# A change to a kernel

A Trainium2 kernel in raw Bass. Each change is traced through the code before it is run; then its result is given, and at the end why.

## The inputs

From the reference program:

~~~python
kernel_name = 'mk_adaln_d1_jaxref_r8_9a4510'
~~~

The reference program's inputs, by name, type and shape:

~~~text
L0_attn_x: float32 [8, 512, 128]
L0_attn_norm_w: float32 [128]
L0_attn_Wq: float32 [64, 128]
L0_attn_Wk: float32 [64, 128]
L0_attn_Wv: float32 [64, 128]
L0_attn_wi_w: float32 [1, 128]
L0_attn_wi_b: float32 [1]
L0_attn_wf_w: float32 [1, 128]
L0_attn_wf_b: float32 [1]
L0_attn_Wo: float32 [64, 128]
L0_attn_bo: float32 [64]
L0_attn_Wout: float32 [128, 64]
L0_ffn_Wr: float32 [128, 8]
L0_ffn_br: float32 [8]
L0_ffn_W1: float32 [8, 128, 256]
L0_ffn_b1: float32 [8, 256]
L0_ffn_W2: float32 [8, 256, 128]
L0_ffn_b2: float32 [8, 128]
L0_c: float32 [8, 128]
L0_wmod: float32 [128, 768]
~~~

## The kernel

This version passes the check below. Parts that the changes do not touch are left out, as marked.

~~~python
import concourse.bass as bass
from concourse import mybir
from contextlib import ExitStack
def adaln_mlstm_moe_kernel(
    nc: bass.Bass,
    x_in: bass.AP,
    norm_w: bass.AP,
    Wq: bass.AP,
    Wk: bass.AP,
    Wv: bass.AP,
    wi_w: bass.AP,
    wi_b: bass.AP,
    wf_w: bass.AP,
    wf_b: bass.AP,
    Wo: bass.AP,
    bo: bass.AP,
    Wout: bass.AP,
    Wr: bass.AP,
    br: bass.AP,
    W1: bass.AP,
    b1: bass.AP,
    W2: bass.AP,
# ... lines 23 to 26 left out
):
# ... lines 28 to 30 left out
    ALU = mybir.AluOpType
    ACT = mybir.ActivationFunctionType
    P = 128
    B, T, D = x_in.shape
    DH = Wq.shape[0]
    E = Wr.shape[1]
    FF = W1.shape[2]
    NT = T // P
    NU = FF // P
    N = E * NU
    LAG = 3
    NMOD = wmod.shape[1] // D
    LN_EPS, RMS_EPS = 1e-5, 1e-6
    SCALE = float(DH) ** -0.5
    FAR = 1e30
    NZ = DH + 2
    NVO = NZ + DH
    NS = DH + 1
    LO = 32
    GK = P
    R_C, R_B1, R_WI, R_WF, R_NORM, R_END = 0, B, B + E * NU, B + E * NU + 1, B + E * NU + 2, B + E * NU + 3
    WIDTH = [T - P * j for j in range(NT)]
    START = [sum(WIDTH[:j]) for j in range(NT)]
    NW = sum(WIDTH)
    CONSTS = 8 + E
    POOL_STEPS = (1, 8, 9, 10, 11, 12, 13, 14, 15)
    LAST_STEPS = (1, 4, 6, 8, 10, 12)
    CHUNKS = ((0, 1), (1, 2), (2, 4), (4, E))
    ctx = ExitStack()
    with ctx:
        def sb(name, shape, dt=fp32):
            return ctx.enter_context(nc.sbuf_tensor(name, shape, dt))
        def sem(name):
            return ctx.enter_context(nc.semaphore(name))
# ... lines 65 to 79 left out
        w2_raw = sb("w2_raw", [P, E, NU, D])
        b2_raw = sb("b2_raw", [GK, D])
# ... lines 82 to 101 left out
        b1_sel = sb("b1_sel", [P, N, LO + E])
# ... lines 103 to 110 left out
        gates_d = nc.dram_tensor("gates_d", [B, E * T], fp32).ap()
# ... lines 112 to 155 left out
        bank = [ctx.enter_context(nc.psum_tensor(f"bank{k}", [P, 512], fp32)) for k in range(8)]
        up_bank, gate_bank, y_bank = bank[0:4], bank[3], bank[4]
# ... lines 158 to 163 left out
        s_w1 = sem("s_w1")
        s_w2 = sem("s_w2")
        s_b2 = sem("s_b2")
        s_x0 = sem("s_x0")
# ... lines 168 to 184 left out
        s_mask0 = sem("s_mask0")
        s_b1 = sem("s_b1")
        s_b2w = sem("s_b2w")
        s_b2s = sem("s_b2s")
        s_b2z = sem("s_b2z")
        s_b2h = sem("s_b2h")
        s_b2l = sem("s_b2l")
        s_whi = sem("s_whi")
        s_wlo = sem("s_wlo")
        s_st = [sem(f"s_st{k}") for k in range(2)]
        s_mv = [sem(f"s_mv{k}") for k in range(2)]
        s_ve = [sem(f"s_ve{k}") for k in range(2)]
        s_rs = [sem(f"s_rs{k}") for k in range(2)]
        s_xc = [sem(f"s_xc{k}") for k in range(2)]
        s_xn = [sem(f"s_xn{k}") for k in range(2)]
        s_xT = sem("s_xT")
        s_hT = sem("s_hT")
# ... lines 202 to 265 left out
        def vzo(j, start, stop):
            o = j % 2 * NVO
            return (bA, bB)[j // 2][:, o + start:o + stop]
# ... lines 269 to 271 left out
        def row(ap, b):
            return ap[:, bass.ds(b * T, T)]
        def row2(ap, b):
            return ap[:, b % 2 * T:(b % 2 + 1) * T]
        def bcast(ap, n):
            return ap.unsqueeze(2).to_broadcast([ap.shape[0], ap.shape[1], n])
        def wait_apart(eng, of, value):
            eng.wait_ge(of, value)
        def pool_steps(live):
            return POOL_STEPS if live(N) else LAST_STEPS
        def los(n, by_pool, steps=POOL_STEPS):
            return sum(1 for m in range(n + 1) if (m % N in steps) == by_pool)
        def last_turns(body):
            body(B - 3, True, True, False, lambda n: True)
            body(B - 2, True, False, False, lambda n: True)
            body(B - 1, False, False, False, lambda n: n < N)
        @block.sync
        def _(sp):
            def load_x(b, n, of):
                sp.dma_start(x_all[:, b * T:(b + n) * T].rearrange("p (j d) -> p j d", j=n * NT),
                             x_v[b:b + n].rearrange("b p j d -> p b j d").rearrange("p b j d -> p (b j) d")).then_inc(of, 16)
# ... lines 293 to 304 left out
            sp.dma_start(w1_raw[:, :, :], W1.rearrange("e h f -> h e f")).then_inc(s_w1, 16)
            sp.dma_start(w2_raw[:, :, :, :].rearrange("f e u h -> f (e u) h"),
                         W2.rearrange("e (u f) h -> f (e u) h", f=P)).then_inc(s_w2, 16)
            sp.dma_start(b2_raw[0:E, :], b2).then_inc(s_b2, 16)
            sp.dma_start(b2_raw[LO:LO + E, :], b2).then_inc(s_b2, 16)
            load_x(2, B - 2, s_x_rest)
            def gates_out(b):
                sp.wait_ge(s_grow, b + 1)
                sp.dma_start(gates_d[b].rearrange("(e t) -> e t", e=E), gate_rows[:, :]).then_inc(s_gst, 16)
                if b >= 2:
                    sp.wait_ge(s_hg, (b - 1) * N)
                sp.wait_ge(s_gst, 16 * (b + 1))
                for k, (lo, hi) in enumerate(CHUNKS):
                    sp.dma_start(gate_bc[b % 2][:, lo:hi, :].rearrange("p e t -> p (e t)"),
                                 gates_d[b, lo * T:hi * T].partition_broadcast(P)).then_inc(s_gbc[k], 16)
# ... lines 320 to 328 left out
        def _(pool):
# ... lines 330 to 349 left out
            pool.wait_ge(s_const, CONSTS)
            def norm(k, b, first=False):
                wait_apart(pool, s_mv[k], b + 1)
                g.tensor_scalar(var_eps[k][:, :], mv[k][:, :, 1], LN_EPS, None, ALU.add).then_inc(s_ve[k], 1)
                if k == 0 and not first:
                    wait_apart(pool, s_xT, b)
                g.tensor_tensor(xn[k][:, :, :], row(x_all, b).rearrange("p (j d) -> p j d", j=NT),
                                bcast(mv[k][:, :, 0], D), ALU.subtract).then_inc(s_xc[k], 1)
                pool.wait_ge(s_ve[k], b + 1)
                g.tensor_tensor(rstd[k][:, :], var_eps[k][:, :], minus_half[:, :], ALU.pow).then_inc(s_rs[k], 1)
                pool.wait_ge(s_xc[k], b + 1)
                wait_apart(pool, s_rs[k], b + 1)
                g.tensor_tensor(xn[k][:, :, :], xn[k][:, :, :], bcast(rstd[k][:, :], D), ALU.mult).then_inc(s_xn[k], 1)
            def body(b, end, start, ahead, live):
                m1, m2 = b + 1, b + 2
                for t in range(LAG, N + LAG):
                    if t == 7 and end:
                        norm(1, m1)
                    if t == 8 and start:
                        pool.wait_ge(s_mse, m2 + 1)
                        g.tensor_tensor(rms[:, :], ms_eps[:, :], minus_half[:, :], ALU.pow).then_inc(s_rms, 1)
                    if t == 5 and ahead:
                        norm(0, b + 3)
                    if t == 10 and end:
                        pool.wait_ge(s_h2, m1 + 1)
                        pool.wait_ge(s_h2hi, m1 + 1)
                        g.tensor_tensor(row2(h2_lo, m1), h2T[:, :], row2(h2_hi, m1).bitcast(fp32), ALU.subtract).then_inc(s_h2lo, 1)
                    if live(t - 1) and (t - 1) % N in pool_steps(live):
                        k = (t - 1) % 4
                        pool.wait_ge(s_hghi, b * N + t)
                        g.tensor_tensor(hg_lo[k][:, :], hg[k][:, :], hg_hi[k][:, :].bitcast(fp32), ALU.subtract).then_inc(s_lo_pool, 1)
            norm(0, 0, first=True)
            g.memset(b1_sel[:, :, :], 0.0).then_inc(s_mask0, 1)
            g.memset(mask_e[:, :, :], 0.0).then_inc(s_mask0, 1)
            pool.wait_ge(s_mask0, 2)
            g.affine_select(out=mask_e[:, :, :], in_=mask_e[:, :, :], compare_op=ALU.not_equal, fill=1.0, base=0,
                            pattern=[[1, E], [0, NU], [-1, E]], channel_multiplier=0).then_inc(s_mask0, 1)
            body(-2, False, True, True, lambda n: False)
            body(-1, True, True, True, lambda n: n >= N)
            for b in range(B - 3):
                body(b, True, True, True, lambda n: True)
            last_turns(body)
        @block.scalar
        def _(act):
            a = nc.scalar
            act.dma_start(small_rows[R_WF:R_NORM, :], wf_w).then_inc(s_small, 16)
            act.dma_start(small_rows[R_NORM:R_END, :], norm_w.rearrange("(a n) -> a n", a=1)).then_inc(s_small, 16)
            act.dma_start(qk_raw[0:DH, :], Wq).then_inc(s_wqko, 16)
# ... lines 398 to 402 left out
            def weights(p, j):
                last = a.activation(ew[:, START[j]:START[j] + P], mb[:, j, :], ACT.Exp, bias=a_col[:, j:j + 1], scale=-1.0)
                if j < NT - 1:
                    last = a.activation(ew[:, START[j] + P:START[j] + WIDTH[j]], bB[:, P * (j + 1):T],
                                        ACT.Exp, bias=a_col[:, j:j + 1], scale=-1.0)
                last.then_inc(s_E, 1)
            def body(b, end, start, ahead, live, weights_hi=False):
                m1, m2 = b + 1, b + 2
                for t in range(LAG, N + LAG):
                    if t == 10 and end:
                        a.activation(row2(h2_hi, m1), bC[:, :], ACT.Identity, bias=mods[:, 3, bass.ds(m1, 1)],
                                     scale=mods[:, 4, bass.ds(m1, 1)]).then_inc(s_h2hi, 1)
                    if t == 7 and start:
                        act.wait_ge(s_qk, m2 + 1)
                        a.activation(kk[DH:2 * DH, :], bB[DH:2 * DH, :], ACT.Copy)
                        a.activation(qq[0:DH, :], bB[0:DH, :], ACT.Copy).then_inc(s_qkT, 1)
                    if live(t - 1):
                        k = (t - 1) % 4
                        act.wait_ge(s_hg, b * N + t)
                        a.activation(hg_hi[k][:, :], hg[k][:, :], ACT.Copy).then_inc(s_hghi, 1)
                    if weights_hi and t == 7:
                        act.wait_ge(s_w1, 16)
                        a.activation(w1_hi[:, :, :], w1_raw[:, :, :], ACT.Copy).then_inc(s_whi, 1)
                        act.wait_ge(s_w2, 16)
                        a.activation(w2_hi[:, :, :, :], w2_raw[:, :, :, :], ACT.Copy).then_inc(s_whi, 1)
                    if t == 4 and end:
                        act.wait_ge(s_hhT, m1 + 1)
                        a.activation(hhT[:, :], bB[0:DH, :], ACT.Copy).then_inc(s_hhc, 1)
                    if t == 5 and start:
                        act.wait_ge(s_xT, m2 + 1)
                        a.activation(hT[:, :], bA[:, :], ACT.Identity, bias=mods[:, 0, bass.ds(m2, 1)],
                                     scale=mods[:, 1, bass.ds(m2, 1)]).then_inc(s_hT, 1)
                    if t == 6 and start:
                        a.activation(sq[:, :], bA[:, :], ACT.Square, bias=mods[:, 0, bass.ds(m2, 1)],
                                     scale=mods[:, 1, bass.ds(m2, 1)]).then_inc(s_sq, 1)
                    if t == 8 and start:
                        a.activation(h_ga[:, :], hT[:, :], ACT.Copy, scale=mods[:, 2, bass.ds(m2, 1)]).then_inc(s_hga, 1)
                    if t == 9 and end:
                        act.wait_ge(s_x2T, m1 + 1)
                        a.activation(h2T[:, :], bC[:, :], ACT.Identity, bias=mods[:, 3, bass.ds(m1, 1)],
                                     scale=mods[:, 4, bass.ds(m1, 1)]).then_inc(s_h2, 1)
                    if t == 10 and start:
                        act.wait_ge(s_zo, m2 + 1)
                        a.activation(th[:, :, :], zo[:, :, :], ACT.Tanh, scale=0.5).then_inc(s_th, 1)
                    if t == 12 and end:
                        act.wait_ge(s_td, m1 + 1)
                        a.activation(top_e2[:, :], top_d[:, :], ACT.Exp).then_inc(s_te, 1)
                    if start and t in (14, 15, 16):
                        if t == 14:
                            act.wait_ge(s_mask, m2 + 1)
                        if t == 16:
                            weights(m2, 3)
                        weights(m2, t - 14)
                    if t == N - 2 and end:
                        act.wait_ge(s_gT, m1 + 1)
                        if m1 >= 1:
                            act.wait_ge(s_gst, 16 * m1)
                        a.activation(gate_rows[:, :], gate_bank[0:E, :], ACT.Copy).then_inc(s_grow, 1)
                        a.activation(row2(gateT, m1)[0:E, :], gate_bank[0:E, :], ACT.Copy).then_inc(s_ghi, 1)
                if live(N - 1):
                    act.wait_ge(s_dn, b * N + N)
                    a.activation(y_sb[:, :], y_bank[:, :], ACT.Copy, scale=mods[:, 5, bass.ds(b, 1)]).then_inc(s_ysb, 1)
            body(-2, False, True, True, lambda n: False, weights_hi=True)
            body(-1, True, True, True, lambda n: n >= N)
            for b in range(B - 3):
                body(b, True, True, True, lambda n: True)
            last_turns(body)
        @block.vector
        def _(dve):
            v = nc.vector
            def norm_stats(k, b):
                for j in range(NT):
                    last = v.bn_stats(stats[k][:, j, :], x_all[:, bass.ds(b * T + j * P, P)])
                last.then_inc(s_st[k], 1)
            def norm_aggr(k, b):
                wait_apart(dve, s_st[k], b + 1)
                for j in range(NT):
                    last = v.bn_aggr(mv[k][:, j, :], stats[k][:, j, :])
                last.then_inc(s_mv[k], 1)
            v.memset(gateT[:, :].bitcast(fp32), 0.0).then_inc(s_zero, 1)
            dve.wait_ge(s_colsT, 1)
            v.tensor_copy(cols[:, :], bank[0][:, 0:R_END]).then_inc(s_cols, 1)
            dve.wait_ge(s_tanhc, 1)
            v.scalar_tensor_tensor(silu_c[:, :], tanh_c[:, :], 1.0, cols[:, R_C:R_C + B], ALU.add, ALU.mult).then_inc(s_silu, 1)
            dve.wait_ge(s_x0, 16)
            norm_stats(0, 0)
            norm_aggr(0, 0)
            dve.wait_ge(s_wT, 1)
            nw = cols[:, R_NORM:R_NORM + 1]
            v.tensor_scalar(wqk[:, :], bank[1][:, 0:2 * DH], nw, SCALE, ALU.mult, ALU.mult)
            v.tensor_scalar(wvzo[:, 0:DH], bank[2][:, 0:DH], nw, None, ALU.mult)
            v.tensor_scalar(wvzo[:, DH:NZ], cols[:, R_WI:R_WF + 1], nw, None, ALU.mult)
            v.tensor_scalar(wvzo[:, NZ:NVO], bank[2][:, DH:2 * DH], nw, None, ALU.mult)
            v.tensor_copy(woutT[:, :], bank[3][0:DH, 0:D]).then_inc(s_proj, 1)
            dve.wait_ge(s_mod, 1)
            md = bank[4][:, 0:NMOD * B].rearrange("p (m b) -> p m b", m=NMOD)
            for m in (3, 0):
                v.tensor_scalar(mods[:, m, :], md[:, m, :], 0.5, None, ALU.mult)
                last = v.tensor_scalar(mods[:, m + 1, :], md[:, m + 1, :], 0.5, 1.0, ALU.mult, ALU.add)
            last.then_inc(s_mods, 1)
            for n, m in enumerate((2, 5)):
# ... lines 504 to 507 left out
            dve.wait_ge(s_dve0, 1)
            v.tensor_scalar(sign_g[:, :, :], sign_g[:, :, :], 2.0, -1.0, ALU.mult, ALU.add)
            v.tensor_tensor(mag_g[:, 0, :], mag_g[:, 0, :], mods[:, 2, :], ALU.max)
            v.tensor_tensor(mag_g[:, 1, :], mag_g[:, 1, :], mods[:, 5, :], ALU.max).then_inc(s_dve0, 1)
# ... lines 512 to 515 left out
            def row_diag():
                dve.wait_ge(s_dve0, 3)
                v.tensor_tensor(diag_ga[:, :, :], ident[:, :].unsqueeze(1).to_broadcast([P, B, D]),
                                bcast(mods[:, 2, :], D), ALU.mult).then_inc(s_diag, 1)
            def row_weights():
                dve.wait_ge(s_gab, 2)
                for n in range(2):
                    v.scalar_tensor_tensor(wout_ga[:, 4 * n:4 * n + 4, :],
                                           bank[n][0:DH, :].rearrange("p (b d) -> p b d", b=4), 0.5,
                                           woutT[:, :].unsqueeze(1).to_broadcast([DH, 4, D]),
                                           ALU.mult, ALU.mult).then_inc(s_wga, 1)
            def b1_parts():
                dve.wait_ge(s_mask0, 3)
                v.tensor_scalar(neg_b1[:, :], cols[:, R_B1:R_WI], -1.0, None, ALU.mult)
                for o in (0, LO):
                    last = v.tensor_tensor(b1_sel[:, :, o:o + E], mask_e[:, :, :], bcast(cols[:, R_B1:R_WI], E), ALU.mult)
                last.then_inc(s_b1, 1)
            def b2_parts():
                dve.wait_ge(s_b2w, 1)
                dve.wait_ge(s_b2, 32)
                for o in (0, LO):
                    last = v.tensor_tensor(b2_raw[o:o + E, :], b2_raw[o:o + E, :], bank[2][o:o + E, 0:D], ALU.add)
                last.then_inc(s_b2s, 1)
                v.memset(b2_hi[:, :].bitcast(fp32), 0.0)
                v.memset(b2_lo[:, :].bitcast(fp32), 0.0).then_inc(s_b2z, 1)
                dve.wait_ge(s_b2z, 1)
                dve.wait_ge(s_b2s, 1)
                v.tensor_copy(b2_hi[0:E, :], b2_raw[0:E, :])
                v.tensor_copy(b2_hi[LO:LO + E, :], b2_raw[LO:LO + E, :]).then_inc(s_b2h, 1)
                dve.wait_ge(s_b2h, 1)
                v.tensor_tensor(b2_lo[0:E, :], b2_raw[0:E, :], b2_hi[0:E, :].bitcast(fp32), ALU.subtract).then_inc(s_b2l, 1)
            def weights_lo(n, q):
                raw, hi, lo = ((w1_raw, w1_hi, w1_lo), (w2_raw, w2_hi, w2_lo))[n]
                dve.wait_ge(s_whi, n + 1)
                v.tensor_tensor(lo[:, 2 * q:2 * q + 2], raw[:, 2 * q:2 * q + 2], hi[:, 2 * q:2 * q + 2].bitcast(fp32),
                                ALU.subtract).then_inc(s_wlo, 1)
            def scores_times_weights(m, j):
                src = (bC[:, 0:T], bA[:, 0:WIDTH[1]], bC[:, 0:WIDTH[2]], bA[:, WIDTH[1]:T])[j]
                dve.wait_ge(s_E, m * NT + (1, 2, 4, 3)[j])
                dve.wait_ge(s_S, m * NT + (1, 3, 4, 3)[j])
                w = ew[:, START[j]:START[j] + WIDTH[j]]
                v.tensor_tensor(w, w, src, ALU.mult).then_inc(s_P, 1)
            def body(b, end, start, ahead, live, first=False):
                m1, m2 = b + 1, b + 2
                def middle(t):
                    if end:
                        if t == 3:
                            dve.wait_ge(s_den, m1 * 2 + 2)
                            v.reciprocal(rden[:, :], den[:, :]).then_inc(s_rd, 1)
                        if t == 6:
                            wait_apart(dve, s_x1, m1 + 1)
                            norm_stats(1, m1)
                        if t == 11:
                            dve.wait_ge(s_lgp, m1 + 1)
                            v.tensor_tensor(lg[:, :, :], bC[:, 0:NT * E].rearrange("p (j e) -> p j e", j=NT),
                                            br_bc[:, :].unsqueeze(1).to_broadcast([P, NT, E]), ALU.add).then_inc(s_lg, 1)
                        if t == 12:
                            dve.wait_ge(s_mx, m1 + 1)
                            v.tensor_tensor(top_d[:, :], mx[:, :, 1], mx[:, :, 0], ALU.subtract).then_inc(s_td, 1)
                            for j in range(NT):
                                last = v.max_index(ix[:, j, :], mx[:, j, :], lg[:, j, :])
                            last.then_inc(s_ix, 1)
                        if t == 13:
                            dve.wait_ge(s_te, m1 + 1)
                            v.tensor_scalar(top_s[:, :], top_e2[:, :], 1.0, None, ALU.add).then_inc(s_ts, 1)
                            dve.wait_ge(s_ix, m1 + 1)
                            v.tensor_tensor(gate_a[:, :, :], iota_b, ix[:, :, 0:1].to_broadcast([P, NT, E]), ALU.is_equal)
                            v.tensor_tensor(gate_b[:, :, :], iota_b, ix[:, :, 1:2].to_broadcast([P, NT, E]), ALU.is_equal)
                    if start:
                        if t == 7:
                            dve.wait_ge(s_qkT, m2 + 1)
                            v.tensor_tensor(kk[0:DH, :], bB[DH:2 * DH, :], kk[DH:2 * DH, :].bitcast(fp32), ALU.subtract)
                            v.tensor_tensor(qq[DH:2 * DH, :], bB[0:DH, :], qq[0:DH, :].bitcast(fp32), ALU.subtract).then_inc(s_kqlo, 1)
                        if t == 8:
                            v.tensor_copy(qz[DH:2 * DH, :], qq[0:DH, :]).then_inc(s_qz, 1)
                        if t == 9:
                            dve.wait_ge(s_rms, m2 + 1)
                            v.tensor_tensor(rms2[:, :], rms[:, :], rms[:, :], ALU.mult).then_inc(s_rms2, 1)
                            v.reciprocal(rms_inv[:, :], rms[:, :])
                            v.tensor_copy(vs[:, :, DH], rms[:, :])
                    if ahead and t == 4:
                        norm_stats(0, b + 3)
                def after(t):
                    if end:
                        if t == 3:
                            dve.wait_ge(s_rd, m1 + 1)
                            v.tensor_tensor(hh[:, :, :], uh[:, :, :], bcast(rden[:, :], DH), ALU.mult).then_inc(s_hh, 1)
                        if t == 5:
                            dve.wait_ge(s_x1p, m1 + 1)
                            v.tensor_tensor(row(x_all, m1), row(x_all, m1), bC[:, :], ALU.add).then_inc(s_x1, 1)
                        if t == 6:
                            norm_aggr(1, m1)
# ... lines 608 to 612 left out
                        if t == 13:
                            dve.wait_ge(s_ts, m1 + 1)
                            v.reciprocal(top_g[:, 0, :], top_s[:, :]).then_inc(s_g1, 1)
                    if end and t == 13:
                        dve.wait_ge(s_g1, m1 + 1)
                        v.tensor_tensor(top_g[:, 1, :], top_g[:, 0, :], top_e2[:, :], ALU.mult).then_inc(s_g2, 1)
# ... lines 619 to 621 left out
                        dve.wait_ge(s_gab2, m1 + 1)
                        v.tensor_tensor(gates[:, :, :], gate_a[:, :, :], gate_b[:, :, :], ALU.add).then_inc(s_gates, 1)
                    if start:
                        if t == 7:
                            dve.wait_ge(s_ms, m2 + 1)
                            v.tensor_scalar(ms_eps[:, :], bA[:, 0:NT], RMS_EPS, None, ALU.add).then_inc(s_mse, 1)
                        if t == 9:
                            dve.wait_ge(s_vz, m2 + 1)
                            for j in range(NT):
                                last = v.scalar_tensor_tensor(zo[:, j, :], vzo(j, NZ, NVO), rms[:, j:j + 1],
                                                              bo_bc[:, :], ALU.mult, ALU.add)
                            last.then_inc(s_zo, 1)
                            dve.wait_ge(s_vz, m2 + 1)
                            for j in range(NT):
                                last = v.scalar_tensor_tensor(zg[:, j, :], vzo(j, DH, NZ), rms[:, j:j + 1],
                                                              zb_bc[:, :], ALU.mult, ALU.add)
                            last.then_inc(s_z, 1)
                            wait_apart(dve, s_z, m2 + 1)
                            v.tensor_tensor_scan(zp[:, :], ones[:, 0:NT - 1], zg[:, 0:NT - 1, 1], 0.0, ALU.mult, ALU.add).then_inc(s_zp, 1)
                            dve.wait_ge(s_rms2, m2 + 1)
                            for h in range(2):
                                last = v.tensor_tensor(vs[:, 2 * h:2 * h + 2, 0:DH], vz[h][:, :, 0:DH],
                                                       bcast(rms2[:, 2 * h:2 * h + 2], DH), ALU.mult)
                            last.then_inc(s_v, 1)
                        if t == 11:
                            dve.wait_ge(s_F, m2 + 1)
                            v.tensor_tensor(a_col[:, :], zg[:, :, 0], bA[:, F0:F0 + NT], ALU.subtract).then_inc(s_a, 1)
                        if t == 12:
                            dve.wait_ge(s_aT, m2 + 1)
                            v.tensor_tensor_scan(m_row[0:1, :], bA[0:1, :], neg_row[0:1, :], -3e38, ALU.max, ALU.max).then_inc(s_M, 1)
                        if t == 13:
                            dve.wait_ge(s_Mb, m2 + 1)
                            v.tensor_tensor(mb[:, :, :], bB[:, :].rearrange("p (j t) -> p j t", j=NT),
                                            far[:, :].unsqueeze(1).to_broadcast([P, NT, P]), ALU.add).then_inc(s_mask, 1)
                        if t in (14, 15):
                            scores_times_weights(m2, t - 14)
                        if t == 16:
                            scores_times_weights(m2, 3)
                            scores_times_weights(m2, 2)
                    if ahead and t == 4:
                        if first:
                            dve.wait_ge(s_xn[0], 1)
                        norm_aggr(0, b + 3)
                for t in range(LAG, N + LAG):
                    if live(t):
                        n, k = t % N, t % 4
                        own = b if t < N else b + 1
                        if n in [NU * lo for lo, hi in CHUNKS]:
                            dve.wait_ge(s_gbc[[NU * lo for lo, hi in CHUNKS].index(n)], 16 * (own + 1))
                        dve.wait_ge(s_up, b * N + (t + 1))
                        v.scalar_tensor_tensor(hg[k][:, :], up_bank[n % 4][:, :], neg_b1[:, n:n + 1],
                                               gate_bc[own % 2][:, n // NU, :], ALU.max, ALU.mult).then_inc(s_hg, 1)
                    if t == N - 1 and end:
                        dve.wait_ge(s_ghi, m1 + 1)
                        v.tensor_tensor(row2(gateT, m1)[LO:LO + E, :], gate_rows[:, :],
                                        row2(gateT, m1)[0:E, :].bitcast(fp32), ALU.subtract).then_inc(s_glo, 1)
                    middle(t)
                    if live(t - 1) and (t - 1) % N not in pool_steps(live):
                        k = (t - 1) % 4
                        dve.wait_ge(s_hghi, b * N + t)
                        v.tensor_tensor(hg_lo[k][:, :], hg[k][:, :], hg_hi[k][:, :].bitcast(fp32), ALU.subtract).then_inc(s_lo_dve, 1)
                    after(t)
                    if first and t == 6:
                        row_diag()
                    if first and t == 17:
                        row_weights()
                    if first and t == 8:
                        b1_parts()
                    if first and t == 17:
                        b2_parts()
                    if first and t in (10, 11, 12, 13):
                        weights_lo(0, t - 10)
                    if end and not live(0) and t in (4, 8, 9, 10):
                        weights_lo(1, (4, 8, 9, 10).index(t))
                if start:
                    dve.wait_ge(s_pv, m2 + 1)
                    v.tensor_tensor(den[:, :], pv[:, :, DH], rms_inv[:, :], ALU.max).then_inc(s_den, 1)
                    dve.wait_ge(s_th, m2 + 1)
                    v.scalar_tensor_tensor(uh[:, :, :], th[:, :, :], 1.0, pv[:, :, 0:DH], ALU.add, ALU.mult)
                    dve.wait_ge(s_den, m2 * 2 + 1)
                    v.scalar_tensor_tensor(den[:, :], pv[:, :, DH], -1.0, den[:, :], ALU.mult, ALU.max).then_inc(s_den, 1)
                if live(N - 1):
                    dve.wait_ge(s_yT, b + 1)
                    v.tensor_tensor(row(x_all, b), row(x_all, b), bC[:, :], ALU.add).then_inc(s_o, 1)
            F0 = 8
            pv = bA[:, 0:NT * NS].rearrange("p (j n) -> p j n", j=NT)
            vz = [k[:, 0:2 * NVO].rearrange("p (j n) -> p j n", j=2) for k in (bA, bB)]
            iota_b = iota_e[:, :].unsqueeze(1).to_broadcast([P, NT, E])
            dve.wait_ge(s_bc, 80)
            dve.wait_ge(s_x_row1, 16)
            body(-2, False, True, True, lambda n: False, first=True)
            dve.wait_ge(s_x_rest, 16)
            body(-1, True, True, True, lambda n: n >= N)
            for b in range(B - 3):
                body(b, True, True, True, lambda n: True)
            last_turns(body)
        @block.tensor
        def _(pe):
            t_ = nc.tensor
            pe.wait_ge(s_const, 3)
            pe.wait_ge(s_small, 80)
            t_.transpose(bank[0][:, 0:R_END], small_rows[:, :], ident[0:R_END, 0:R_END]).then_inc(s_colsT, 1)
            pe.wait_ge(s_wqko, 48)
            pe.wait_ge(s_wvo, 32)
            t_.transpose(bank[1][:, 0:2 * DH], qk_raw[:, :], ident[:, :])
            t_.transpose(bank[2][:, 0:2 * DH], vo_raw[:, :], ident[:, :])
            t_.transpose(bank[3][0:DH, 0:D], wout_raw[:, :], ident[:, :]).then_inc(s_wT, 1)
            pe.wait_ge(s_silu, 1)
            pe.wait_ge(s_wmod, 16)
            for m in range(NMOD):
                last = t_.matmul(bank[4][:, m * B:(m + 1) * B], wmod_sb[:, m * D:(m + 1) * D], silu_c[:, :], start=True, stop=True)
            last.then_inc(s_mod, 1)
            pe.wait_ge(s_proj, 1)
            pe.wait_ge(s_const, CONSTS)
            def row_weights(n):
                pe.wait_ge(s_diag, 1)
                t_.matmul(bank[n][:, :], ones[:, :], diag_ga[:, 4 * n:4 * n + 4, :].rearrange("p b d -> p (b d)"),
                          start=True, stop=True).then_inc(s_gab, 1)
            def scores(j, dst):
                t_.matmul(dst, kk[:, j * P:(j + 1) * P], qq[:, j * P:T], start=True, stop=False)
                t_.matmul(dst, kk[:, j * P:(j + 1) * P], qz[:, j * P:T], start=False, stop=True).then_inc(s_S, 1)
            def chain(b, end, start, t):
                m1, m2 = b + 1, b + 2
                if end:
                    if t == 4:
                        pe.wait_ge(s_hga, m1 + 1)
                        pe.wait_ge(s_rd, m1 + 1)
                        for j in range(NT):
                            t_.matmul(bC[:, j * P:(j + 1) * P], h_ga[:, j * P:(j + 1) * P], ident[:, :], start=j == 0, stop=False,
                                      is_transpose=True, skip_group_check=True)
                        wait_apart(pe, s_hh, m1 + 1)
# ... lines 753 to 755 left out
                    if t == 5:
                        wait_apart(pe, s_hhc, m1 + 1)
                        wg = wout_ga[:, :, :].rearrange("p b d -> p (b d)")[:, bass.ds(m1 * D, D)]
                        for j in range(NT):
                            last = t_.matmul(bC[:, j * P:(j + 1) * P], hhT[:, j * P:(j + 1) * P], wg, start=False, stop=j == NT - 1,
                                             skip_group_check=True)
                        last.then_inc(s_x1p, 1)
                if start:
                    if t == 4:
                        pe.wait_ge(s_xn[0], m2 + 1)
                        if end:
                            pe.wait_ge(s_den, m1 * 2 + 2)
                        for j in range(NT):
# ... lines 769 to 773 left out
                    if t == 7:
# ... lines 775 to 777 left out
                        last.then_inc(s_ms, 1)
                if end:
                    if t == 9:
                        pe.wait_ge(s_xn[1], m1 + 1)
                        for j in range(NT):
                            last = t_.transpose(bC[:, j * P:(j + 1) * P], xn[1][:, j, :], ident[:, :])
                        last.then_inc(s_x2T, 1)
                if start:
                    if t == 11:
# ... lines 787 to 789 left out
                        F = bA[:, F0:F0 + NT]
                        t_.matmul(F, tri[:, :], zg[:, :, 1], start=True, stop=False, skip_group_check=True)
                        pe.wait_ge(s_zp, m2 + 1)
                        t_.matmul(F[:, 1:NT], ones[:, :], zp[:, :], start=False, stop=True, skip_group_check=True).then_inc(s_F, 1)
                    if t == 12:
                        pe.wait_ge(s_a, m2 + 1)
                        for j in range(NT):
                            last = t_.transpose(bA[0:1, j * P:(j + 1) * P], a_col[:, j:j + 1], ident[:, :])
                        last.then_inc(s_aT, 1)
                        if end:
                            pe.wait_ge(s_lg, m1 + 1)
                        pe.wait_ge(s_qz, m2 + 1)
# ... lines 802 to 813 left out
                        pe.wait_ge(s_P, m2 * NT + NT)
                        for q in range(NT):
                            for j in range(q + 1):
                                o = START[j] + (q - j) * P
                                last = t_.matmul(bA[:, q * NS:(q + 1) * NS], ew[:, o:o + P], vs[:, j, :], start=j == 0, stop=j == q)
                        last.then_inc(s_pv, 1)
            def keep_busy(n):
                for _ in range(n):
                    t_.matmul(bank[3][:, 0:P], ident[:, :], ones[:, :], start=True, stop=True)
            def body(b, end, start, ahead, live, first=False, opening=False):
                for t in range(LAG, N + LAG):
                    if first and t > LAG or opening and t < N - 1:
                        keep_busy(2)
                    if opening and t == 5:
                        pe.wait_ge(s_wga, 2)
                    if live(t):
                        n = t % N
                        e, u = divmod(n, NU)
                        own = b if t < N else b + 1
                        if opening and t == N:
                            pe.wait_ge(s_wlo, 8)
                            pe.wait_ge(s_h2lo, 1)
                        if t == N and not opening:
                            pe.wait_ge(s_h2lo, own + 1)
                        if b * N + t >= 4:
                            pe.wait_ge(s_hg, b * N + (t - 3))
                        if t == N - 1 and end:
                            pe.wait_ge(s_ghi, b + 2)
                        w_hi, w_lo = (w[:, e, u * P:(u + 1) * P] for w in (w1_hi, w1_lo))
                        hx, hl, dst = row2(h2_hi, own), row2(h2_lo, own), up_bank[n % 4][:, :]
                        t_.matmul(dst, w_hi, hx, start=True, stop=False)
                        t_.matmul(dst, w_lo, hx, start=False, stop=False)
                        t_.matmul(dst, w_hi, hl, start=False, stop=True).then_inc(s_up, 1)
                    if live(t - LAG):
                        n, k = (t - LAG) % N, (t - LAG) % 4
                        e, u = divmod(n, NU)
                        w_hi, w_lo = w2_hi[:, e, u, :], w2_lo[:, e, u, :]
                        pe.wait_ge(s_hghi, b * N + (n + 1))
                        t_.matmul(y_bank[:, :], w_hi, hg_hi[k][:, :], start=n == 0, stop=False)
                        t_.matmul(y_bank[:, :], w_lo, hg_hi[k][:, :], start=False, stop=False)
                        if n == 0:
                            pe.wait_ge(s_glo, b + 1)
                            t_.matmul(y_bank[:, :], b2_hi[:, :], row2(gateT, b), start=False, stop=False)
                            t_.matmul(y_bank[:, :], b2_lo[:, :], row2(gateT, b), start=False, stop=False)
                        if n in pool_steps(live):
                            pe.wait_ge(s_lo_pool, b * los(N - 1, True) + los(n, True, pool_steps(live)))
                        else:
                            pe.wait_ge(s_lo_dve, b * los(N - 1, False) + los(n, False, pool_steps(live)))
                        t_.matmul(y_bank[:, :], w_hi, hg_lo[k][:, :], start=False, stop=n == N - 1).then_inc(s_dn, 1)
                    if t == N - 2 and end:
                        pe.wait_ge(s_gates, b + 2)
                        if live(N - 5):
                            pe.wait_ge(s_hg, b * N + (N - 4))
                        for k in range(NT):
                            last = t_.transpose(gate_bank[0:E, k * P:(k + 1) * P], gates[:, k, :], ident[:, :])
                        last.then_inc(s_gT, 1)
                    if t == 9 and start:
                        wait_apart(pe, s_kqlo, b + 3)
                        pe.wait_ge(s_mse, b + 3)
                        for j in range(NT):
                            last = t_.matmul(vzo(j, 0, NVO), hT[:, j * P:(j + 1) * P], wvzo[:, :], start=True, stop=True)
                        last.then_inc(s_vz, 1)
                    if t == 11 and end:
                        pe.wait_ge(s_h2hi, b + 2)
                        for j in range(NT):
                            last = t_.matmul(bC[:, j * E:(j + 1) * E], h2T[:, j * P:(j + 1) * P], wr_sb[:, :], start=True, stop=True)
                        last.then_inc(s_lgp, 1)
                    chain(b, end, start, t)
                    if first and t in (8, 10):
                        row_weights((t - 8) // 2)
                    if first and t == 12:
                        pe.wait_ge(s_b1, 1)
                        pe.wait_ge(s_w2, 16)
                        for n in range(N):
                            last = t_.matmul(bank[2][0:LO + E, 0:D], b1_sel[:, n, :], w2_raw[:, n // NU, n % NU, :],
                                             start=n == 0, stop=n == N - 1)
                        last.then_inc(s_b2w, 1)
                if live(N - 1):
                    pe.wait_ge(s_ysb, b + 1)
                    for k in range(NT):
                        last = t_.transpose(bC[:, k * P:(k + 1) * P], y_sb[:, k * P:(k + 1) * P], ident[:, :])
                    last.then_inc(s_yT, 1)
            F0 = 8
            body(-2, False, True, True, lambda n: False, first=True)
            pe.wait_ge(s_bc, 80)
            pe.wait_ge(s_zero, 1)
            pe.wait_ge(s_b2l, 1)
            body(-1, True, True, True, lambda n: n >= N, opening=True)
            for b in range(B - 3):
                body(b, True, True, True, lambda n: True)
            last_turns(body)
_INS = ["L0_attn_x", "L0_attn_norm_w", "L0_attn_Wq", "L0_attn_Wk", "L0_attn_Wv", "L0_attn_wi_w", "L0_attn_wi_b",
        "L0_attn_wf_w", "L0_attn_wf_b", "L0_attn_Wo", "L0_attn_bo", "L0_attn_Wout", "L0_ffn_Wr", "L0_ffn_br",
        "L0_ffn_W1", "L0_ffn_b1", "L0_ffn_W2", "L0_ffn_b2", "L0_c", "L0_wmod"]
def kernel(**inputs):
    import numpy as _np
    import concourse.bacc as _bacc
    from concourse import mybir as _mybir
    from concourse.bass_utils import run_bass_kernel_spmd as _run
    nc = _bacc.Bacc("TRN2", target_bir_lowering=False, num_devices=1)
    arrays, args = {}, []
    for name in _INS:
        a = _np.ascontiguousarray(inputs[name])
        arrays[f"in_{name}_dram"] = a
        args.append(nc.dram_tensor(f"in_{name}_dram", a.shape, _mybir.dt.from_np(a.dtype), kind="ExternalInput").ap())
    shape = inputs["L0_attn_x"].shape
    args.append(nc.dram_tensor("out_0_dram", shape, _mybir.dt.float32, kind="ExternalOutput").ap())
# ... lines 921 to 924 left out
~~~

## The check

Each version is built for the chip and then run in the instruction-level simulator with its race detector on. The run must end, and the outputs must be finite and agree with the reference within bounds. A version can fail by a data race, a semaphore race, a deadlock, NaN or inf, wrong values, a read of memory that it has not written, or a refusal by the build. The simulator fills memory that was never written with NaN and refuses most reads of bytes that still belong to an earlier tile.

## Change 1, to the kernel above

~~~diff
--- before.py
+++ after.py
@@ -360,15 +360,17 @@
                 pool.wait_ge(s_xc[k], b + 1)
                 wait_apart(pool, s_rs[k], b + 1)
                 g.tensor_tensor(xn[k][:, :, :], xn[k][:, :, :], bcast(rstd[k][:, :], D), ALU.mult).then_inc(s_xn[k], 1)
-            def body(b, end, start, ahead, live):
+            def body(b, end, start, ahead, live, opening=False):
                 m1, m2 = b + 1, b + 2
                 for t in range(LAG, N + LAG):
-                    if t == 7 and end:
+                    if t == 7 and end and not opening:
                         norm(1, m1)
-                    if t == 8 and start:
+                    if t == (6 if opening else 8) and start:
                         pool.wait_ge(s_mse, m2 + 1)
                         g.tensor_tensor(rms[:, :], ms_eps[:, :], minus_half[:, :], ALU.pow).then_inc(s_rms, 1)
-                    if t == 5 and ahead:
+                    if t == 7 and opening:
+                        norm(1, m1)
+                    if t == (11 if opening else 5) and ahead:
                         norm(0, b + 3)
                     if t == 10 and end:
                         pool.wait_ge(s_h2, m1 + 1)
@@ -385,7 +387,7 @@
             g.affine_select(out=mask_e[:, :, :], in_=mask_e[:, :, :], compare_op=ALU.not_equal, fill=1.0, base=0,
                             pattern=[[1, E], [0, NU], [-1, E]], channel_multiplier=0).then_inc(s_mask0, 1)
             body(-2, False, True, True, lambda n: False)
-            body(-1, True, True, True, lambda n: n >= N)
+            body(-1, True, True, True, lambda n: n >= N, opening=True)
             for b in range(B - 3):
                 body(b, True, True, True, lambda n: True)
             last_turns(body)
@@ -534,7 +536,7 @@
                 dve.wait_ge(s_b2w, 1)
                 dve.wait_ge(s_b2, 32)
                 for o in (0, LO):
-                    last = v.tensor_tensor(b2_raw[o:o + E, :], b2_raw[o:o + E, :], bank[2][o:o + E, 0:D], ALU.add)
+                    last = v.tensor_tensor(b2_raw[o:o + E, :], b2_raw[o:o + E, :], y_bank[o:o + E, 0:D], ALU.add)
                 last.then_inc(s_b2s, 1)
                 v.memset(b2_hi[:, :].bitcast(fp32), 0.0)
                 v.memset(b2_lo[:, :].bitcast(fp32), 0.0).then_inc(s_b2z, 1)
@@ -555,7 +557,7 @@
                 dve.wait_ge(s_S, m * NT + (1, 3, 4, 3)[j])
                 w = ew[:, START[j]:START[j] + WIDTH[j]]
                 v.tensor_tensor(w, w, src, ALU.mult).then_inc(s_P, 1)
-            def body(b, end, start, ahead, live, first=False):
+            def body(b, end, start, ahead, live, first=False, opening=False):
                 m1, m2 = b + 1, b + 2
                 def middle(t):
                     if end:
@@ -655,7 +657,7 @@
                                             far[:, :].unsqueeze(1).to_broadcast([P, NT, P]), ALU.add).then_inc(s_mask, 1)
                         if t in (14, 15):
                             scores_times_weights(m2, t - 14)
-                        if t == 16:
+                        if t == 16 and not opening:
                             scores_times_weights(m2, 3)
                             scores_times_weights(m2, 2)
                     if ahead and t == 4:
@@ -663,6 +665,11 @@
                             dve.wait_ge(s_xn[0], 1)
                         norm_aggr(0, b + 3)
                 for t in range(LAG, N + LAG):
+                    if opening and t == N:
+                        scores_times_weights(m2, 3)
+                        scores_times_weights(m2, 2)
+                        for q in range(4):
+                            weights_lo(1, q)
                     if live(t):
                         n, k = t % N, t % 4
                         own = b if t < N else b + 1
@@ -683,16 +690,14 @@
                     after(t)
                     if first and t == 6:
                         row_diag()
-                    if first and t == 17:
+                    if first and t == 12:
                         row_weights()
                     if first and t == 8:
                         b1_parts()
-                    if first and t == 17:
+                    if opening and t == N + 1:
                         b2_parts()
-                    if first and t in (10, 11, 12, 13):
-                        weights_lo(0, t - 10)
-                    if end and not live(0) and t in (4, 8, 9, 10):
-                        weights_lo(1, (4, 8, 9, 10).index(t))
+                    if first and t in (10, 11, 13, 17):
+                        weights_lo(0, (10, 11, 13, 17).index(t))
                 if start:
                     dve.wait_ge(s_pv, m2 + 1)
                     v.tensor_tensor(den[:, :], pv[:, :, DH], rms_inv[:, :], ALU.max).then_inc(s_den, 1)
@@ -711,7 +716,7 @@
             dve.wait_ge(s_x_row1, 16)
             body(-2, False, True, True, lambda n: False, first=True)
             dve.wait_ge(s_x_rest, 16)
-            body(-1, True, True, True, lambda n: n >= N)
+            body(-1, True, True, True, lambda n: n >= N, opening=True)
             for b in range(B - 3):
                 body(b, True, True, True, lambda n: True)
             last_turns(body)
@@ -820,10 +825,19 @@
             def keep_busy(n):
                 for _ in range(n):
                     t_.matmul(bank[3][:, 0:P], ident[:, :], ones[:, :], start=True, stop=True)
+            def b2_products():
+                pe.wait_ge(s_b1, 1)
+                pe.wait_ge(s_w2, 16)
+                for n in range(N):
+                    last = t_.matmul(y_bank[0:LO + E, 0:D], b1_sel[:, n, :], w2_raw[:, n // NU, n % NU, :],
+                                     start=n == 0, stop=n == N - 1)
+                last.then_inc(s_b2w, 1)
             def body(b, end, start, ahead, live, first=False, opening=False):
                 for t in range(LAG, N + LAG):
-                    if first and t > LAG or opening and t < N - 1:
+                    if first and t > LAG or opening and LAG < t < N - 3:
                         keep_busy(2)
+                    if opening and t == LAG:
+                        b2_products()
                     if opening and t == 5:
                         pe.wait_ge(s_wga, 2)
                     if live(t):
@@ -831,7 +845,7 @@
                         e, u = divmod(n, NU)
                         own = b if t < N else b + 1
                         if opening and t == N:
-                            pe.wait_ge(s_wlo, 8)
+                            pe.wait_ge(s_wlo, 4)
                             pe.wait_ge(s_h2lo, 1)
                         if t == N and not opening:
                             pe.wait_ge(s_h2lo, own + 1)
@@ -848,6 +862,9 @@
                         n, k = (t - LAG) % N, (t - LAG) % 4
                         e, u = divmod(n, NU)
                         w_hi, w_lo = w2_hi[:, e, u, :], w2_lo[:, e, u, :]
+                        if b == 0 and n == 0:
+                            pe.wait_ge(s_wlo, 8)
+                            pe.wait_ge(s_b2l, 1)
                         pe.wait_ge(s_hghi, b * N + (n + 1))
                         t_.matmul(y_bank[:, :], w_hi, hg_hi[k][:, :], start=n == 0, stop=False)
                         t_.matmul(y_bank[:, :], w_lo, hg_hi[k][:, :], start=False, stop=False)
@@ -860,7 +877,7 @@
                         else:
                             pe.wait_ge(s_lo_dve, b * los(N - 1, False) + los(n, False, pool_steps(live)))
                         t_.matmul(y_bank[:, :], w_hi, hg_lo[k][:, :], start=False, stop=n == N - 1).then_inc(s_dn, 1)
-                    if t == N - 2 and end:
+                    if t == (N - 3 if opening else N - 2) and end:
                         pe.wait_ge(s_gates, b + 2)
                         if live(N - 5):
                             pe.wait_ge(s_hg, b * N + (N - 4))
@@ -881,13 +898,6 @@
                     chain(b, end, start, t)
                     if first and t in (8, 10):
                         row_weights((t - 8) // 2)
-                    if first and t == 12:
-                        pe.wait_ge(s_b1, 1)
-                        pe.wait_ge(s_w2, 16)
-                        for n in range(N):
-                            last = t_.matmul(bank[2][0:LO + E, 0:D], b1_sel[:, n, :], w2_raw[:, n // NU, n % NU, :],
-                                             start=n == 0, stop=n == N - 1)
-                        last.then_inc(s_b2w, 1)
                 if live(N - 1):
                     pe.wait_ge(s_ysb, b + 1)
                     for k in range(NT):
@@ -897,7 +907,6 @@
             body(-2, False, True, True, lambda n: False, first=True)
             pe.wait_ge(s_bc, 80)
             pe.wait_ge(s_zero, 1)
-            pe.wait_ge(s_b2l, 1)
             body(-1, True, True, True, lambda n: n >= N, opening=True)
             for b in range(B - 3):
                 body(b, True, True, True, lambda n: True)
~~~

### Trace

**Step 1. Hunks in order.**
- Pool `body` gains `opening`. In body(-1) the rms power moves from t=8 to t=6, `norm(1, m1)` stays at t=7, and `norm(0, b + 3)` moves from t=5 to t=11. Touches mv[0], var_eps[0], xn[0], rms, s_rms, s_xn.
- The Pool call passes `opening=True`.
- `b2_parts` reads y_bank (bank 4) in place of bank[2].
- DVE `body` gains `opening`. The scores of j=3 and j=2 move to the head of t==N, followed by four `weights_lo(1, q)`.
- DVE `row_weights` moves from t=17 to t=12. `b2_parts` moves to body(-1), t=N+1. `weights_lo(0, …)` runs at t=10, 11, 13, 17.
- PE: `b2_products` into bank 4 at body(-1), t=LAG. keep_busy now covers 3<t<N-3. The s_wlo wait becomes 4. New waits s_wlo 8 and s_b2l 1 stand at b=0, n=0. The opening's gate transposes move to t=N-3. The old b2 product block and the early s_b2l wait are removed.

The constants fit E=8, NU=2, N=16, NT=4, B=8, so t runs 3..18.

**Step 2. b2 through bank 4.** Does anything else own bank 4? DVE reads `md` there before body(-2), and PE reaches body(-1) only after waits on later DVE work such as s_kqlo. `b2_products` waits s_b1 1 (DVE, body(-2), t=8) and s_w2 16. `b2_parts` waits `s_b2w, 1`. The next bank-4 write is the y matmul at b=0, n=0, after `pe.wait_ge(s_b2l, 1)`, which follows both bank reads through s_b2s. The DVE operands are one PSUM and one SBUF input at partitions 0 and 32, which is legal. The first y matmul has start=True, which per the Trainium skill's PSUM page clears the written-bits over the bank's quadrants it writes. Closed.

**Step 3. s_wlo.** Can 4 be met by w2 parts? DVE issues the four w1 parts in body(-2) and the w2 parts in body(-1), and VectorE is strict FIFO, so the first four increments are the w1 ones. The y path then waits for 8 before w2_lo is read. Closed.

**Step 4. Scores before hg at t=16.** Could DVE wait for PE while PE waits for DVE? DVE needs s_E 7 and 8 (ACT at t=16, ahead of its s_hg wait at t=17) and s_S 7 and 8. PE up matmuls at t=16, 17, 18 of body(-1) have b*N+t = 0, 1, 2, below 4, so they do not wait on s_hg. They need s_wlo 4, already given in body(-2), and s_h2lo 1 from Pool. PE can reach its score steps; part of `chain` is left out (802-813), but no printed wait closes a cycle.

**Step 5. Gate transposes at t=13.** They wait s_gates 1, made in DVE `after(13)` ahead of the s_Mb wait there. The earlier needs (s_lgp at PE t=11, s_aT at PE chain t=12, s_te at ACT t=12) all precede PE t=13. keep_busy last writes bank 3 at t=12, so the gate rows are not overwritten. ACT reads bank 3 at t=14. The next PE write of bank 3 is up n=3 in body(0). DVE waits s_ghi at t=15, then raises s_P, and PE waits `s_P, m2 * NT + NT` before pv. This stays ordered.

**Step 6. row_weights at t=12.** PE gives s_gab at t=8 and t=10 from s_diag (DVE t=6). Banks 0 and 1 are rewritten at t=16 and 17 of body(-1), after PE waited s_wga 2 at t=5. Closed.

**Step 7. Pool order, deadlock side.** In body(-1) Pool waits s_mse 2 (DVE after(7)) before `norm(1, 0)`. Does DVE up to after(7) need xn[1]? Only PE chain t=9 reads it, so no. At t=11 norm(0, 2) waits s_mv[0] 3 (DVE t=4) and s_xT 2 (PE t=4). No cycle.

**Step 8. Pool order, reuse of mv[0].** norm(0, 2) reads `mv[k][:, :, 1]` and `bcast(mv[k][:, :, 0], D)`. The next writer is DVE `norm_aggr(0, b + 3)` with b=0, at body(0) t=4; its only printed wait is `s_st[k]`, an increment of DVE's own. What orders the write after Pool's reads? In the other turns Pool runs norm(0) at t=5 and rms at t=8, and DVE waits `s_rms, m2 + 1` at t=9; that wait covers the earlier Pool reads of mv[0]. In body(-1), the rms now precedes norm(0, 2), so s_rms 2 says nothing of it.

**Step 9. Search for another path.** Pool increments after norm(0, 2)'s first reads are s_ve[0], s_xc[0], s_rs[0] and s_xn[0] at 3, then s_lo_pool 1 at t=18 (step 17%16=1 is in POOL_STEPS). s_h2lo 1 comes at t=10, ahead of norm(0, 2).
- s_xn[0] ≥ 3 is awaited by PE in chain(4) of body(0).
- s_lo_pool ≥ 1 is awaited by PE in body(0) t=4 for y n=1.
Both come after PE's up matmul of t=4. DVE at t=4 waits s_up 5, which is that up matmul. PE's earlier waits there are s_hg 1, and at t=3 s_wlo, s_b2l, s_hghi, s_glo and s_lo_dve (n=0 is not a Pool step). None comes from Pool's t=11 work.
DVE's own waits from body(-1) t=11 to body(0) after(4) are s_te, s_Mb, s_E, s_S, s_up, s_gbc, s_hghi, s_pv, s_th, s_den, s_rd, s_b2w and the like. These come from ACT, PE, sync or DVE. ACT waits on nothing of Pool there. The `if first` wait on s_xn[0] applies to body(-2) only.
The first edge from Pool back to DVE is s_up 6 at t=5, one step too late.

**Step 10. Is the overlap of bytes real?** norm_aggr writes `mv[k][:, j, :]` for all j with k=0, the same buffer that Pool reads; `mv` is indexed by k alone, with no parity of b. The engines run unsynchronized except through semaphores, as the Trainium skill's architecture page states. This is a write after read with nothing between. In time Pool would usually be far ahead, so values would probably be right, but no order is stated.

**Step 11. Remaining places.** rms rewritten at Pool t=6 waits s_mse 2, issued by DVE after its body(-2) reads of rms. xn[0] rewriting is guarded by s_xT 2. var_eps[0] and rstd[0] belong to Pool.

**Step 12. Weighing.** The b2, wlo and gate moves close by their waits. The mv[0] reuse between Pool norm(0, 2) and DVE norm_aggr(0, 3) has lost its ordering wait in the printed code; the left-out chain lines are the only place where another edge could lie. Forecast: a data race on mv[0].

Verdict before the run: it fails with a data race (chance of passing: 14 in 100).

### Result

The version failed with a data race.

~~~text
RaceCondition: Single-core race (core 0)
WRITE(mv0) without proper synchronization with prior op READ(mv0) which is Pool instruction #45, but this WRITE is only synchronized with Pool instructions through #44.
Prior Instruction I-216 :  PL TensorScalarPtr wait:S[s_mv0]>=3 out=[dt.float32@var_eps0_set:[[4, 128], [1, 4]]] in=[dt.float32@mv0_set+1:[[8, 128], [2, 4]], 0.00001] op0=AluOpType.add reverse0=False op1=AluOpType.bypass reverse1=False apply_transpose=False is_tensor_scalar_addr=False is_scalar_tensor_tensor=False is_tensor_tensor_scan=False negate_second_output=False  update:S[s_ve0]++1
Current Instruction I-1277 : DVE BNStatsAggregate wait:S[s_st0]>=4 out=[dt.float32@mv0_set:[[8, 128], [1, 2]]] in=[dt.float32@stats0_set:[[24, 128], [1, 6]]] 
~~~

## Trying a fix

Step 8 found this fault: DVE I-1277, the `norm_aggr(0, 3)` write of mv0 behind s_st0>=4, is covered only through Pool #44, while Pool #45 (I-216, behind s_mv0>=3) reads it in `norm(0, 2)`. DVE needs s_xn[0] at 3, the `first` wait extended to every turn.

~~~diff
--- before.py
+++ after.py
@@ -662,6 +662,5 @@
                             scores_times_weights(m2, 2)
                     if ahead and t == 4:
-                        if first:
-                            dve.wait_ge(s_xn[0], 1)
+                        dve.wait_ge(s_xn[0], b + 3)
                         norm_aggr(0, b + 3)
                 for t in range(LAG, N + LAG):
~~~

`norm(0, b + 2)` brings s_xn[0] to b + 3 after both reads of mv[0], through its waits on s_ve, s_xc and s_rs. At b=0 it needs s_mv[0] 3 and s_xT 2, both from t=4 of body(-1), so no cycle appears. The next increment follows s_mv[0] from behind this wait. The left-out chain lines, with the moved gate, score and b2 work, leave some risk of a second fault. Chance of passing: 87 in 100.

The patched version passed the check.

The run confirms that the added wait closes the mv[0] race and that no other check fails; the patched version was not run on a chip. The patch cures the fault and keeps the whole change. Because s_xn[0] also stands for Pool's pow and multiply, body(0) gives up any overlap of those two ops with `norm_aggr(0, 3)`. The forecast's place for s_xT 2 rests on left-out PE lines.

## Why change 1 failed

Before the change, DVE's wait on s_rms at t=9 protected mv[0], since Pool's norm came ahead of its rms power. The deciding rule is in the Trainium skill's architecture page: engines meet only through semaphores, and unsynchronized access to the same memory is a hazard. A chip could therefore take batch 3's statistics for batch 2 if Pool ran late; this was not run.

The trace in hindsight. The trace's forecast was right, and steps 8 and 9 decided it.

One statement is false. Step 12 says "the left-out chain lines are the only place where another edge could lie", but parts of DVE's `after` are left out too, beside `wait_ge(s_gab2, m1 + 1)`. The message closes that doubt, and the patched version passed with the one wait added.

Step 7's s_xT from PE t=4 rests on left-out increments, and step 10's "Pool would usually be far ahead" is a guess. The recounted values 7, 8, 5, 6 and 3 hold.

To carry over. When an engine's steps are reordered, list every earlier read that another engine's wait covered only because it preceded the increment, and check that each rewrite of a reused buffer is still ordered after the buffer's last read, by a direct wait or by a chain of waits through other engines.
